# A change to a kernel

A Trainium2 kernel in Tile for eight cores. Each change is traced through the code before it is run; then its result is given, and at the end why.

## The inputs

From the reference program:

~~~python
kernel_name = 'mk_adaln_ffn_d1_seqx_r4_41576d'
~~~

The reference program's inputs, by name, type and shape, before any split over the cores:

~~~text
x: bfloat16 [2, 1024, 256]
cond_1024: bfloat16 [2, 256]
L0_cond_Wx: bfloat16 [256, 256]
L0_cond_Wh: bfloat16 [256, 256]
L0_cond_b: bfloat16 [256]
L0_ffn_shared_w1: bfloat16 [1024, 256]
L0_ffn_shared_w2: bfloat16 [256, 1024]
L0_ffn_experts_w1: bfloat16 [8, 1024, 256]
L0_ffn_experts_w2: bfloat16 [8, 256, 1024]
L0_ffn_gate_w: bfloat16 [8, 256]
~~~

## The kernel

This version passes the check below. Lines that stand in the diff are not repeated here, as marked.

~~~python
from concourse import mybir, bass
from concourse.masks import make_identity
ACT = mybir.ActivationFunctionType
ALU = mybir.AluOpType
# ... lines 5 to 17 stand in the diff
        "L0_ffn_experts_w1": (AXES, None, None),
        "L0_ffn_experts_w2": (AXES, None, None),
        "L0_ffn_shared_w1": (AXES, None),
        "L0_ffn_shared_w2": (None, AXES),
    }
def kernel(tc, ins, outs):
    nc = tc.nc
    out = outs[0][:, :, :].flatten_outer_dims()
    x = ins["x"][:, :, :].flatten_outer_dims()
    G8 = [list(range(8))]
    pid = nc.sync.partition_id()
    pid_v = nc.vector.partition_id()
# ... lines 30 to 50 stand in the diff
        wh = cp.tile([128, 2, 256], BF, name="wh")
        cond = cp.tile([1, 256], BF, name="cond")
        auxw = cp.tile([65, 256], BF, name="auxw")
        gw = cp.tile([8, 256], BF, name="gw")
        w1n = [cp.tile([128, 4, 256], BF, name=f"w1n{i}") for i in range(2)]
# ... lines 56 to 191 stand in the diff
                if s > 0:
                    for m in range(2):
# ... lines 194 to 201 stand in the diff
                    hprev = lambda k, hn=hn: hn[:, k, :]
                nc.scalar.activation(dst, t[:, :, r * NCH:(r + 1) * NCH], ACT.Tanh)
                for f in fill.get(s, []):
                    f()
                if s >= 10 and b2:
                    b2.pop(0)()
        with tc.collective(replica_groups=G8, shared_outs=[srecv[:], wrecv[:]], sems=5) as cc:
            cc.remote_dma_broadcast_einops(srecv[:], ssend[:], remote_sem=cc.sems[4], repeat="R p f -> S p R f")
            for j in range(4):
                cc.remote_dma_broadcast_einops(wrecv[:, :, j, :], wsend[:, j, :], remote_sem=cc.sems[j], repeat="R p f -> S p R f")
# ... lines 212 to 311 stand in the diff
                for e2 in range(2):
# ... lines 313 to 322 stand in the diff
                    for e2 in range(2):
                        e = 2 * ep + e2
                        for i in range(2):
                            for k in range(2):
                                nc.tensor.matmul(p[:, e2, i, :], lhsT=wrecv[:, e, j, k * 256 + i * 128:k * 256 + (i + 1) * 128], rhs=xe[:, k, e, :], start=(k == 0), stop=(k == 1))
                    a = wp.tile([128, 2, 2, 128], BF, name="a")
# ... lines 329 to 341 stand in the diff
~~~

## The check

Each version is built for the chip and then run in the instruction-level simulator with its race detector on. The run must end, and the outputs must be finite and agree with the reference within bounds. A version can fail by a data race, a semaphore race, a deadlock, NaN or inf, wrong values, a read of memory that it has not written, or a refusal by the build. The simulator fills memory that was never written with NaN and refuses most reads of bytes that still belong to an earlier tile. Tile gives a tile its slot at its first write; tiles of one tag take their slots in the order in which the code first writes them, while other ready work may be reordered; a deadlock over slots is found when the kernel is built. The race detector takes semaphore waits and drains, with what follows from them, as order. Queue order serves between TensorE's matmuls and transposes, except in the row-tile case below; on another engine it does not order a compute instruction's write after an earlier compute instruction's read, whatever the distance. It also counts as data races, when nothing orders them, two engines on one PSUM bank and 32-partition quadrant, reads included; two matmuls from different row tiles of one tiling mode into one bank and quadrant; and two Pool instructions in which different Q7 cores both read or both write the same 16 partitions, the cores being counted from each operand's start partition. A wait on an engine's compute instruction covers its earlier compute instructions. Most reads of SBUF or PSUM bytes last written under another tensor's name are refused, padding included.

## Change 1, to the kernel above

~~~diff
--- before.py
+++ after.py
@@ -5,13 +5,17 @@
 BF = mybir.dt.bfloat16
 HF = mybir.dt.float16
 F32 = mybir.dt.float32
+U32 = mybir.dt.uint32
 AXES = ("core_a", "core_b", "hbm")
 L = 8
+HL = L // 2
 W = 16
-NCH = 33
+NTOK = 256
+NC = NTOK // L
+NCH = NC + 1
 HALO = W + L
-NTOK = 256
-NX = HALO + NTOK
+HC = HALO // L
+NXC = HC + NC
 def input_shard_spec():
     return {
         "cond_1024": ("core_a", None),
@@ -30,21 +34,10 @@
     with (
         tc.sbuf_pool(name="c", bufs=1) as cp,
         tc.sbuf_pool(name="w", bufs=3) as wp,
+        tc.psum_pool(name="p1", bufs=3) as p1p,
+        tc.psum_pool(name="pm", bufs=1) as pmp,
         tc.manual_schedule(engines={mybir.EngineType.PE, mybir.EngineType.Activation}),
     ):
-        ident = cp.tile([128, 128], BF, name="ident")
-        make_identity(nc, ident[:])
-        identH = cp.tile([128, 128], HF, name="identH")
-        nc.gpsimd.tensor_copy(identH[:], ident[:])
-        iota = cp.tile([128, 128], HF, name="iota")
-        nc.gpsimd.iota(iota[:], [[1, 128]], base=0, channel_multiplier=0, allow_small_or_imprecise_dtypes=True)
-        ones = cp.tile([128, 128], BF, name="ones")
-        nc.gpsimd.memset(ones[:], 1.0)
-        upper = cp.tile([128, 128], BF, name="upper")
-        nc.gpsimd.affine_select(out=upper[:], in_=ones[:], compare_op=ALU.is_gt, fill=0.0, base=0, pattern=[[1, 128]], channel_multiplier=-1)
-        warm = cp.tile([128, 1], F32, name="warm")
-        nc.vector.memset(warm[:], 0.0)
-        nc.scalar.activation(warm[:], warm[:], ACT.Silu)
         xn = cp.tile([128, 2, 256], BF, name="xn")
         xh = cp.tile([HALO, 256], BF, name="xh")
         wx = cp.tile([128, 2, 256], BF, name="wx")
@@ -56,136 +49,200 @@
         w2n = [cp.tile([128, 2, 512], BF, name=f"w2n{i}") for i in range(2)]
         s1n = cp.tile([128, 256], BF, name="s1n")
         s2n = cp.tile([128, 2, 128], BF, name="s2n")
+        warm = cp.tile([128, 1], F32, name="warm")
+        dz = cp.tile([128, 512], BF, name="dz")
+        nc.vector.memset(warm[:], 0.0)
+        nc.vector.memset(dz[:], 0.0)
         nc.vector.memset(auxw[:], 0.0)
         nc.sync.dma_start(out=xn[:], in_=x[bass.ds(pid * NTOK, NTOK), :].rearrange("(n p) d -> p n d", p=128))
         hstart = nc.sync.snap((pid * NTOK + 2048 - HALO) % 2048, min_val=0, max_val=2048 - HALO)
         nc.sync.dma_start(out=xh[:], in_=x[bass.ds(hstart, HALO), :])
+        nc.scalar.dma_start(out=wx[:], in_=ins["L0_cond_Wx"][:, :].rearrange("(k p) h -> p k h", p=128))
+        nc.scalar.dma_start(out=wh[:], in_=ins["L0_cond_Wh"][:, :].rearrange("(k p) h -> p k h", p=128))
         nc.scalar.dma_start(out=cond[:], in_=ins["cond_1024"][:, :])
-        nc.scalar.dma_start(out=wh[:], in_=ins["L0_cond_Wh"][:, :].rearrange("(k p) h -> p k h", p=128))
-        nc.scalar.dma_start(out=wx[:], in_=ins["L0_cond_Wx"][:, :].rearrange("(k p) h -> p k h", p=128))
         nc.scalar.dma_start(out=auxw[0:1, :], in_=ins["L0_cond_b"][:].unsqueeze(0))
-        nc.scalar.dma_start(out=s1n[:], in_=ins["L0_ffn_shared_w1"][:, :])
-        nc.scalar.dma_start(out=s2n[:], in_=ins["L0_ffn_shared_w2"][:, :].rearrange("(k p) h -> p k h", p=128))
+        nc.scalar.activation(warm[:], warm[:], ACT.Silu)
+        nc.sync.dma_start(out=s1n[:], in_=ins["L0_ffn_shared_w1"][:, :])
+        nc.sync.dma_start(out=s2n[:], in_=ins["L0_ffn_shared_w2"][:, :].rearrange("(k p) h -> p k h", p=128))
         for i in range(2):
             nc.sync.dma_start(out=w1n[i][:], in_=ins["L0_ffn_experts_w1"][0, i * 512:(i + 1) * 512, :].rearrange("(n p) d -> p n d", p=128))
             nc.sync.dma_start(out=w2n[i][:], in_=ins["L0_ffn_experts_w2"][0, :, i * 512:(i + 1) * 512].rearrange("(k p) h -> p k h", p=128))
         nc.sync.dma_start(out=gw[:], in_=ins["L0_ffn_gate_w"][:, :])
+        ident = cp.tile([128, 128], BF, name="ident")
+        make_identity(nc, ident[:])
+        identH = cp.tile([128, 128], HF, name="identH")
+        nc.gpsimd.tensor_copy(identH[:], ident[:])
+        iota8 = cp.tile([128, 8], HF, name="iota8")
+        nc.gpsimd.iota(iota8[:], [[1, 8]], base=0, channel_multiplier=0, allow_small_or_imprecise_dtypes=True)
+        iotaE = cp.tile([128, 128, 4], HF, name="iotaE")
+        nc.gpsimd.iota(iotaE[:], [[1, 128], [0, 4]], base=-1024, channel_multiplier=0, allow_small_or_imprecise_dtypes=True)
+        ones = cp.tile([128, 128], BF, name="ones")
+        nc.gpsimd.memset(ones[:], 1.0)
+        upper0 = cp.tile([128, 128], BF, name="upper0")
+        nc.gpsimd.affine_select(out=upper0[:], in_=ones[:], compare_op=ALU.is_gt, fill=0.0, base=0, pattern=[[1, 128]], channel_multiplier=-1)
+        upper = cp.tile([128, 128], BF, name="upper")
+        nc.gpsimd.affine_select(out=upper[:], in_=upper0[:], compare_op=ALU.not_equal, fill=-1024.0, base=0, pattern=[[1, 128]], channel_multiplier=-1)
         tbl = cp.tile([128, 8], F32, name="tbl")
         nc.vector.memset(tbl[:], 1.0)
         nc.vector.memset(tbl[:, 0:1], 0.0)
         nc.vector.memset(tbl[:, 4:5], 0.0)
         msk = cp.tile([128, 1], F32, name="msk")
-        nc.vector.tensor_copy(msk[:], tbl[:, bass.ds(pid_v, 1)])
-        aux = cp.tile([65, 288], BF, name="aux")
-        nc.vector.memset(aux[:], 0.0)
-        nc.vector.memset(aux[0:1, HALO:NX], 1.0)
-        nc.vector.tensor_copy(aux[0:1, 0:HALO], msk[0:1, 0:1].broadcast_to([1, HALO]))
-        for r in (32, 64):
-            nc.vector.tensor_scalar(aux[r:r + 1, HALO:HALO + 1], msk[r:r + 1, :], -1.0, 1.0, op0=ALU.mult, op1=ALU.add)
-        xT = cp.tile([128, 2, 288], BF, name="xT")
-        gwT = cp.tile([128, 2, 8], BF, name="gwT")
+        onec = cp.tile([1, 1], BF, name="onec")
+        nc.vector.memset(onec[:], 1.0)
         condT = cp.tile([128, 2, 65], BF, name="condT")
         nc.vector.memset(condT[:], 0.0)
-        H = cp.tile([128, 2, 264], HF, name="H")
-        hz = cp.tile([128, 2, NCH], HF, name="hz")
-        nc.vector.memset(hz[:], 0.0)
+        aux = cp.tile([65, 2, NXC, HL], BF, name="aux")
+        nc.vector.memset(aux[:], 0.0)
+        nc.vector.memset(aux[0:1, :, HC:, :], 1.0)
+        nc.vector.tensor_copy(msk[:], tbl[:, bass.ds(pid_v, 1)])
+        nc.vector.tensor_copy(aux[0:1, :, 0:HC, :], msk[0:1, 0:1].unsqueeze(2).unsqueeze(3).broadcast_to([1, 2, HC, HL]))
+        for r in (32, 64):
+            nc.vector.tensor_scalar(aux[r:r + 1, 0, HC, 0:1], msk[r:r + 1, :], -1.0, 1.0, op0=ALU.mult, op1=ALU.add)
+        xT = cp.tile([128, 2, 2, NXC, HL], BF, name="xT")
+        gwT = cp.tile([128, 2, 8], BF, name="gwT")
+        H = cp.tile([128, 2, 2, NCH, HL], HF, name="H")
         hwarm = cp.tile([128, 2, NCH], HF, name="hwarm")
         ssend = cp.tile([128, 512], BF, name="ssend")
         wsend = cp.tile([128, 4, 1024], BF, name="wsend")
         srecv = cp.tile([128, 8, 512], BF, name="srecv")
         wrecv = cp.tile([128, 8, 4, 1024], BF, name="wrecv")
         osend = cp.tile([128, 2, 256], BF, name="osend")
-        orecv = cp.tile([128, 8, 2, 256], BF, name="orecv")
-        with (
-            tc.psum_pool(name="pt", bufs=2) as ptp,
-            tc.psum_pool(name="px", bufs=2) as pxp,
-            tc.psum_pool(name="pm", bufs=1) as pmp,
-        ):
-            pc = pmp.tile([128, 512], F32, name="pc")
-            onec = cp.tile([1, 1], BF, name="onec")
-            nc.vector.memset(onec[:], 1.0)
-            for k in range(2):
-                nc.tensor.matmul(pc[:, k:k + 1], lhsT=cond[:, k * 128:(k + 1) * 128], rhs=onec[:], start=True, stop=True)
-            for r in (32, 64):
-                nc.vector.tensor_copy(condT[:, :, r], pc[:, 0:2])
-            pch = pmp.tile([65, 256], F32, name="pch", tag="pc")
-            for k in range(2):
-                nc.tensor.matmul(pch[:], lhsT=condT[:, k, :], rhs=wh[:, k, :], start=(k == 0), stop=(k == 1))
-            nc.vector.tensor_copy(auxw[32:33, :], pch[32:33, :])
-            hi64 = cp.tile([65, 256], BF, name="hi64")
-            nc.vector.tensor_copy(hi64[64:65, :], pch[64:65, :])
-            nc.vector.tensor_tensor(auxw[64:65, :], pch[64:65, :], hi64[64:65, :], op=ALU.subtract)
-            px = ptp.tile([128, 1024], BF, name="pt")
-            for k in range(2):
-                nc.tensor.transpose(px[:, k * 32:k * 32 + HALO], xh[:, k * 128:(k + 1) * 128], ident[0:HALO, 0:HALO])
-            for k in range(2):
-                for n in range(2):
-                    nc.tensor.transpose(px[:, 64 + k * 256 + n * 128:64 + k * 256 + (n + 1) * 128], xn[:, n, k * 128:(k + 1) * 128], ident[:])
-            nc.vector.tensor_scalar(xT[:, :, 0:HALO], px[:, 0:64].rearrange("p (k t) -> p k t", k=2)[:, :, 0:HALO], msk[:, 0:1], None, op0=ALU.mult)
-            nc.vector.tensor_copy(xT[:, :, HALO:NX], px[:, 64:576].rearrange("p (k t) -> p k t", k=2))
-            nc.vector.memset(xT[:, :, NX:], 0.0)
-            state = {}
-            def job_shared():
-                p = ptp.tile([128, 1024], BF, name="pt")
+        orecv = cp.tile([128, 2, 8, 256], BF, name="orecv")
+        dps = pmp.tile([128, 512], F32, name="dps", tag="pm")
+        for i in range(7):
+            nc.tensor.matmul(dps[:], lhsT=dz[:, 0:128], rhs=dz[:], start=True, stop=True)
+        px = p1p.tile([128, 1024], BF, name="pxt", tag="p1")
+        for n in range(2):
+            for k in range(2):
+                nc.tensor.transpose(px[:, n * 256 + k * 128:n * 256 + (k + 1) * 128], xn[:, n, k * 128:(k + 1) * 128], ident[:])
+            for k in range(2):
+                (nc.vector.tensor_copy if n == 0 else nc.scalar.copy)(xT[:, k, :, HC + n * NC // 2:HC + (n + 1) * NC // 2, :], px[:, n * 256 + k * 128:n * 256 + (k + 1) * 128].rearrange("p (c n l) -> p n c l", n=2, l=HL))
+        for k in range(2):
+            nc.tensor.transpose(px[:, 512 + k * 32:512 + k * 32 + HALO], xh[:, k * 128:(k + 1) * 128], ident[0:HALO, 0:HALO])
+        for k in range(2):
+            nc.vector.tensor_scalar(xT[:, k, :, 0:HC, :], px[:, 512 + k * 32:512 + k * 32 + HALO].rearrange("p (c n l) -> p n c l", n=2, l=HL), msk[:, 0:1], None, op0=ALU.mult)
+        pc = pmp.tile([128, 512], F32, name="pc", tag="pm")
+        for k in range(2):
+            nc.tensor.matmul(pc[:, k:k + 1], lhsT=cond[:, k * 128:(k + 1) * 128], rhs=onec[:], start=True, stop=True)
+        for r in (32, 64):
+            nc.vector.tensor_copy(condT[:, :, r], pc[:, 0:2])
+        pch = pmp.tile([65, 256], F32, name="pch", tag="pm")
+        for k in range(2):
+            nc.tensor.matmul(pch[:], lhsT=condT[:, k, :], rhs=wh[:, k, :], start=(k == 0), stop=(k == 1))
+        nc.vector.tensor_copy(auxw[32:33, :], pch[32:33, :])
+        hi64 = cp.tile([65, 256], BF, name="hi64")
+        nc.vector.tensor_copy(hi64[64:65, :], pch[64:65, :])
+        nc.vector.tensor_tensor(auxw[64:65, :], pch[64:65, :], hi64[64:65, :], op=ALU.subtract)
+        state = {}
+        def job_shared():
+            p = p1p.tile([128, 1024], BF, name="pts", tag="p1")
+            for k in range(2):
+                nc.tensor.transpose(p[:, k * 128:(k + 1) * 128], s1n[:, k * 128:(k + 1) * 128], ident[:])
+            for k in range(2):
+                nc.tensor.transpose(p[:, 256 + k * 128:256 + (k + 1) * 128], s2n[:, k, :], ident[:])
+            nc.vector.tensor_copy(ssend[:], p[:, 0:512])
+        def job_w(j, half):
+            def f():
+                if half == 0:
+                    state[j] = p1p.tile([128, 1024], BF, name="ptw", tag="p1")
+                    for k in range(2):
+                        for i in range(2):
+                            nc.tensor.transpose(state[j][:, k * 256 + i * 128:k * 256 + (i + 1) * 128], w1n[j // 2][:, 2 * (j % 2) + i, k * 128:(k + 1) * 128], ident[:])
+                else:
+                    p = state[j]
+                    for i in range(2):
+                        for k in range(2):
+                            nc.tensor.transpose(p[:, 512 + i * 256 + k * 128:512 + i * 256 + (k + 1) * 128], w2n[j // 2][:, k, (2 * (j % 2) + i) * 128:(2 * (j % 2) + i + 1) * 128], ident[:])
+                    nc.vector.tensor_copy(wsend[:, j, :], p[:])
+            return f
+        def job_gate():
+            p = p1p.tile([128, 1024], BF, name="ptg", tag="p1")
+            for k in range(2):
+                nc.tensor.transpose(p[:, k * 8:(k + 1) * 8], gw[:, k * 128:(k + 1) * 128], ident[0:8, 0:8])
+            nc.vector.tensor_copy(gwT[:], p[:, 0:16].rearrange("p (k e) -> p k e", k=2))
+        lg = cp.tile([128, 2, 8], F32, name="lg")
+        m8 = cp.tile([128, 2, 8], F32, name="m8")
+        ix = cp.tile([128, 2, 8], U32, name="ix")
+        oh = cp.tile([128, 2, 2, 8], BF, name="oh")
+        posb = cp.tile([128, 2, 8], HF, name="posb")
+        htok = cp.tile([128, 2, 256], HF, name="htok")
+        acts = cp.tile([128, 8, NC, 2, HL], BF, name="acts")
+        P = cp.tile([128, 2, 2, 128, 4], HF, name="P")
+        def hsl(k, n):
+            return H[:, k, n, 1:, :].rearrange("p c l -> p (c l)")
+        def logits(n):
+            p = p1p.tile([128, 8], F32, name="pl", tag="p1")
+            for k in range(2):
+                nc.tensor.matmul(p[:], lhsT=hsl(k, n), rhs=gwT[:, k, :], start=(k == 0), stop=(k == 1))
+            nc.vector.tensor_copy(lg[:, n, :], p[:])
+            nc.vector.max(m8[:, n, :], lg[:, n, :])
+            nc.vector.max_index(ix[:, n, :], m8[:, n, :], lg[:, n, :])
+            nc.vector.tensor_tensor(oh[:, n, :, :], iota8[:].unsqueeze(1).broadcast_to([128, 2, 8]), ix[:, n, 0:2].unsqueeze(2).broadcast_to([128, 2, 8]), op=ALU.is_equal)
+        def tok(n):
+            p = p1p.tile([128, 256], HF, name="pht", tag="p1")
+            for k in range(2):
+                nc.tensor.transpose(p[:, k * 128:(k + 1) * 128], hsl(k, n), identH[:])
+            nc.scalar.copy(htok[:, n, :], p[:])
+        def slots(n):
+            p = p1p.tile([128, 8], F32, name="pp", tag="p1")
+            for j in range(2):
+                if n == 1:
+                    nc.tensor.matmul(p[:], lhsT=ones[:], rhs=oh[:, 0, j, :], start=(j == 0), stop=False)
+            for j in range(2):
+                nc.tensor.matmul(p[:], lhsT=upper[:], rhs=oh[:, n, j, :], start=(n == 0 and j == 0), stop=(j == 1))
+            nc.vector.tensor_copy(posb[:, n, :], p[:])
+            for eh in range(2):
+                nc.vector.tensor_tensor(P[:, n, eh, :, :], iotaE[:], posb[:, n, 4 * eh:4 * eh + 4].unsqueeze(1).broadcast_to([128, 128, 4]), op=ALU.is_equal)
+        def shared1(n, i2):
+            p = p1p.tile([128, 2, 128], F32, name="ps", tag="p1")
+            for i in range(2):
                 for k in range(2):
-                    nc.tensor.transpose(p[:, k * 128:(k + 1) * 128], s1n[:, k * 128:(k + 1) * 128], ident[:])
-                for k in range(2):
-                    nc.tensor.transpose(p[:, 256 + k * 128:256 + (k + 1) * 128], s2n[:, k, :], ident[:])
-                nc.vector.tensor_copy(ssend[:], p[:, 0:512])
-            def job_w(j, half):
-                def f():
-                    if half == 0:
-                        state[j] = ptp.tile([128, 1024], BF, name="pt")
-                        for k in range(2):
-                            for i in range(2):
-                                nc.tensor.transpose(state[j][:, k * 256 + i * 128:k * 256 + (i + 1) * 128], w1n[j // 2][:, 2 * (j % 2) + i, k * 128:(k + 1) * 128], ident[:])
-                    else:
-                        p = state[j]
-                        for i in range(2):
-                            for k in range(2):
-                                nc.tensor.transpose(p[:, 512 + i * 256 + k * 128:512 + i * 256 + (k + 1) * 128], w2n[j // 2][:, k, (2 * (j % 2) + i) * 128:(2 * (j % 2) + i + 1) * 128], ident[:])
-                        nc.vector.tensor_copy(wsend[:, j, :], p[:])
-                return f
-            def job_gate():
-                p = ptp.tile([128, 1024], BF, name="pt")
-                for k in range(2):
-                    nc.tensor.transpose(p[:, k * 8:(k + 1) * 8], gw[:, k * 128:(k + 1) * 128], ident[0:8, 0:8])
-                nc.vector.tensor_copy(gwT[:], p[:, 0:16].rearrange("p (k e) -> p k e", k=2))
-            xv = xT[:].rearrange("p k (c l) -> p k l c", l=8)
-            av = aux[:].rearrange("p (c l) -> p l c", l=8)
-            Hv = H[:].rearrange("p k (c l) -> p k l c", l=8)
+                    nc.tensor.matmul(p[:, i, :], lhsT=srecv[:, 2 * i2 + i, k * 128:(k + 1) * 128], rhs=hsl(k, n), start=(k == 0), stop=(k == 1))
+            nc.scalar.activation(acts[:, 2 * i2:2 * i2 + 2, :, n, :], p[:].rearrange("p i (c l) -> p i c l", l=HL), ACT.Silu)
+        with tc.psum_pool(name="px", bufs=2) as pxp:
             groups = {}
             def bulk_parts(q, cuts):
                 t = pxp.tile([128, 2, 512], F32, name="px")
                 groups[q] = t
                 parts = []
                 for lo, hi in zip(cuts[:-1], cuts[1:]):
+                    n, a, b = lo // HL, lo % HL, lo % HL + hi - lo
                     for m in range(2):
-                        def part(m=m, lo=lo, hi=hi):
+                        def part(m=m, lo=lo, hi=hi, n=n, a=a, b=b):
                             o = t[:, m, lo * NCH:hi * NCH].rearrange("p (l c) -> p l c", c=NCH)
                             ms = slice(m * 128, (m + 1) * 128)
                             for k in range(2):
-                                nc.tensor.matmul(o, lhsT=wx[:, k, ms], rhs=xv[:, k, lo:hi, q:q + NCH], start=(k == 0 and lo == 0), stop=False, skip_group_check=True)
-                            nc.tensor.matmul(o, lhsT=auxw[:, ms], rhs=av[:, lo:hi, q:q + NCH], start=False, stop=True, skip_group_check=True)
+                                nc.tensor.matmul(o, lhsT=wx[:, k, ms], rhs=xT[:, k, n, q:q + NCH, a:b].rearrange("p c l -> p l c"), start=(k == 0 and lo == 0), stop=False, skip_group_check=True)
+                            nc.tensor.matmul(o, lhsT=auxw[:, ms], rhs=aux[:, n, q:q + NCH, a:b].rearrange("p c l -> p l c"), start=False, stop=True, skip_group_check=True)
                         parts.append(part)
                 return parts
             fill = {}
-            parts = bulk_parts(0, [0, 2, 5, 8])
+            def add(s, f):
+                fill.setdefault(s, []).append(f)
+            parts = bulk_parts(0, [0, 2, 4, 8])
             parts[0]()
             parts[1]()
-            fill[0] = parts[2:4]
-            fill[2] = parts[4:6]
-            fill[1] = [job_shared]
+            add(0, parts[2])
+            add(0, parts[3])
+            add(1, parts[4])
+            add(2, parts[5])
+            add(2, job_shared)
             b1 = bulk_parts(1, [0, 4, 8])
-            b2 = []
             for i, p in enumerate(b1):
-                fill.setdefault(3 + i, []).append(p)
+                add(3 + i, p)
             seq = [job_w(j, h) for j in range(4) for h in range(2)] + [job_gate]
             for i, p in enumerate(seq):
-                fill.setdefault(3 + i, []).append(p)
+                add(4 + i, p)
+            s0 = W + HL
+            add(s0, lambda: logits(0))
+            add(s0, lambda: tok(0))
+            for i in range(4):
+                add(s0 + i, lambda i=i: shared1(0, i))
+            add(s0 + 2, lambda: slots(0))
+            b2 = []
             hprev = None
             for s in range(W + L):
-                q, r = divmod(s, 8)
+                q, r = divmod(s, L)
                 if s == 9:
                     b2 = bulk_parts(2, [0, 4, 8])
                 t = groups[q]
@@ -194,8 +251,9 @@
                         for k in range(2):
                             nc.tensor.matmul(t[:, m, r * NCH:(r + 1) * NCH], lhsT=wh[:, k, m * 128:(m + 1) * 128], rhs=hprev(k), start=False, stop=True, skip_group_check=True)
                 if s >= W:
-                    dst = Hv[:, :, s - W, :]
-                    hprev = lambda k, s=s: Hv[:, k, s - W, :]
+                    n, a = divmod(r, HL)
+                    dst = H[:, :, n, :, a]
+                    hprev = lambda k, n=n, a=a: H[:, k, n, :, a]
                 else:
                     hn = hwarm if s == W - 1 else wp.tile([128, 2, NCH], HF, name="hn")
                     dst = hn[:]
@@ -212,100 +270,57 @@
             cc.wait_inc(cc.sems[4], 16, acquire=[srecv[:]])
             for j in range(4):
                 cc.wait_inc(cc.sems[j], 16, acquire=[wrecv[:, :, j, :]])
-        with (
-            tc.psum_pool(name="po", bufs=1) as pop,
-            tc.psum_pool(name="py", bufs=1) as pyp,
-            tc.psum_pool(name="p1", bufs=3) as p1p,
-        ):
-            hsl = lambda k, n: H[:, k, 8 + n * 128:8 + (n + 1) * 128]
-            rhs = lambda k: H[:, k, 8:264]
-            pl = p1p.tile([128, 2, 8], F32, name="pl", tag="p1")
-            for n in range(2):
-                for k in range(2):
-                    nc.tensor.matmul(pl[:, n, :], lhsT=hsl(k, n), rhs=gwT[:, k, :], start=(k == 0), stop=(k == 1))
-            pht = p1p.tile([128, 2, 256], HF, name="pht", tag="p1")
-            for n in range(2):
-                for k in range(2):
-                    nc.tensor.transpose(pht[:, n, k * 128:(k + 1) * 128], hsl(k, n), identH[:])
-            lg = cp.tile([128, 2, 8], F32, name="lg")
-            nc.vector.tensor_copy(lg[:], pl[:])
-            m8 = cp.tile([128, 2, 8], F32, name="m8")
-            ix = cp.tile([128, 2, 8], mybir.dt.uint32, name="ix")
-            for n in range(2):
-                nc.vector.max(m8[:, n, :], lg[:, n, :])
-            for n in range(2):
-                nc.vector.max_index(ix[:, n, :], m8[:, n, :], lg[:, n, :])
-            ixf = cp.tile([128, 2, 2], F32, name="ixf")
-            nc.vector.tensor_copy(ixf[:], ix[:, :, 0:2])
-            mka = cp.tile([128, 2, 8], BF, name="mka")
-            mask = cp.tile([128, 2, 8], BF, name="mask")
-            maskf = cp.tile([128, 2, 8], F32, name="maskf")
-            for n in range(2):
-                nc.vector.tensor_scalar(mka[:, n, :], iota[:, 0:8], ixf[:, n, 0:1], None, op0=ALU.is_equal)
-                nc.vector.scalar_tensor_tensor(mask[:, n, :], iota[:, 0:8], ixf[:, n, 1:2], mka[:, n, :], op0=ALU.is_equal, op1=ALU.add)
-            nc.vector.tensor_copy(maskf[:], mask[:])
-            htok = cp.tile([128, 2, 256], HF, name="htok")
-            nc.vector.tensor_copy(htok[:], pht[:])
-            acts = cp.tile([128, 8, 256], BF, name="acts")
-            def shared1(n2):
-                p = p1p.tile([128, 2, 256], F32, name="ps", tag="p1")
-                for i in range(2):
-                    for k in range(2):
-                        nc.tensor.matmul(p[:, i, :], lhsT=srecv[:, 2 * n2 + i, k * 128:(k + 1) * 128], rhs=rhs(k), start=(k == 0), stop=(k == 1))
-                nc.scalar.activation(acts[:, 2 * n2:2 * n2 + 2, :], p[:], ACT.Silu)
-            shared1(0)
-            shared1(1)
-            pp = p1p.tile([128, 2, 8], F32, name="pp", tag="p1")
-            nc.tensor.matmul(pp[:, 0, :], lhsT=upper[:], rhs=mask[:, 0, :], start=True, stop=True)
-            nc.tensor.matmul(pp[:, 1, :], lhsT=ones[:], rhs=mask[:, 0, :], start=True, stop=False)
-            nc.tensor.matmul(pp[:, 1, :], lhsT=upper[:], rhs=mask[:, 1, :], start=False, stop=True)
-            pos = cp.tile([128, 2, 8], F32, name="pos")
-            nc.vector.tensor_copy(pos[:], pp[:])
-            P = cp.tile([128, 2, 8, 128], HF, name="P")
-            for e in range(8):
-                for n in range(2):
-                    nc.vector.tensor_scalar(P[:, n, e, :], iota[:], pos[:, n, e:e + 1], maskf[:, n, e:e + 1], op0=ALU.is_equal, op1=ALU.mult)
-            shared1(2)
-            shared1(3)
-            xe = cp.tile([128, 2, 8, 128], HF, name="xe")
-            def gather(eh, k):
-                p = p1p.tile([128, 4, 128], F32, name="pg", tag="p1")
-                for n in range(2):
-                    nc.tensor.matmul(p[:], lhsT=htok[:, n, k * 128:(k + 1) * 128], rhs=P[:, n, 4 * eh:4 * eh + 4, :], start=(n == 0), stop=(n == 1))
-                (nc.vector.tensor_copy if k == 0 else nc.scalar.copy)(xe[:, k, 4 * eh:4 * eh + 4, :], p[:])
-            po = pop.tile([128, 2, 256], F32, name="po")
+        with tc.psum_pool(name="py", bufs=1, reuse_waits="tile") as pyp:
+            logits(1)
+            tok(1)
+            po = pmp.tile([128, 2, 256], F32, name="po", tag="pm")
             def shared2(n):
                 for h in range(8):
-                    nc.tensor.matmul(po[:, n, :], lhsT=acts[:, h, n * 128:(n + 1) * 128], rhs=srecv[:, h, 256:512], start=(n == 0 and h == 0), stop=False, skip_group_check=True)
+                    nc.tensor.matmul(po[:, n, :], lhsT=acts[:, h, n * NC // 2:(n + 1) * NC // 2, :, :].rearrange("p c n l -> p (c n l)"), rhs=srecv[:, h, 256:512], start=(n == 0 and h == 0), stop=False, skip_group_check=True)
+                nc.tensor.matmul(po[:, n, :], lhsT=ident[:], rhs=xn[:, n, :], start=False, stop=False, skip_group_check=True)
+            shared1(1, 0)
+            shared1(1, 1)
+            slots(1)
+            shared1(1, 2)
+            shared1(1, 3)
             shared2(0)
-            gather(0, 0)
-            gather(0, 1)
+            xe = cp.tile([128, 2, 8, 128], HF, name="xe")
+            def gather(ep):
+                p = p1p.tile([128, 2, 2, 128], F32, name="pg", tag="p1")
+                for n in range(2):
+                    for k in range(2):
+                        nc.tensor.matmul(p[:, k, :, :], lhsT=htok[:, n, k * 128:(k + 1) * 128], rhs=P[:, n, ep // 2, :, 2 * (ep % 2):2 * (ep % 2) + 2].rearrange("p s e -> p e s"), start=(n == 0 and k == 0), stop=(n == 1), skip_group_check=True)
+                nc.vector.tensor_copy(xe[:, 0, 2 * ep:2 * ep + 2, :], p[:, 0, :, :])
+                nc.scalar.copy(xe[:, 1, 2 * ep:2 * ep + 2, :], p[:, 1, :, :])
+            gather(0)
+            gather(1)
             shared2(1)
-            gather(1, 0)
-            gather(1, 1)
             th = cp.tile([128, 2, 1], F32, name="th")
             nc.vector.tensor_tensor(th[:], m8[:, :, 0:1], m8[:, :, 1:2], op=ALU.subtract)
             nc.scalar.activation(th[:], th[:], ACT.Tanh, scale=0.5)
             g12 = cp.tile([128, 2, 2], F32, name="g12")
             nc.vector.tensor_scalar(g12[:, :, 0:1], th[:], 0.5, 0.5, op0=ALU.mult, op1=ALU.add)
             nc.vector.tensor_scalar(g12[:, :, 1:2], th[:], -0.5, 0.5, op0=ALU.mult, op1=ALU.add)
-            gate = cp.tile([128, 2, 8], F32, name="gate")
-            gt2 = cp.tile([128, 2, 8], F32, name="gt2")
-            for n in range(2):
-                nc.vector.tensor_scalar(gate[:, n, :], iota[:, 0:8], ixf[:, n, 0:1], g12[:, n, 0:1], op0=ALU.is_equal, op1=ALU.mult)
-                nc.vector.tensor_scalar(gt2[:, n, :], iota[:, 0:8], ixf[:, n, 1:2], g12[:, n, 1:2], op0=ALU.is_equal, op1=ALU.mult)
-            nc.vector.tensor_add(gate[:], gate[:], gt2[:])
-            Pg = cp.tile([128, 2, 8, 128], HF, name="Pg")
-            G = cp.tile([128, 8, 2, 128], HF, name="G")
+            gt1 = cp.tile([128, 2, 8], F32, name="gt1")
+            gate = cp.tile([128, 2, 8], HF, name="gate")
+            for n in range(2):
+                nc.vector.tensor_scalar(gt1[:, n, :], oh[:, n, 0, :], g12[:, n, 0:1], None, op0=ALU.mult)
+                nc.vector.scalar_tensor_tensor(gate[:, n, :], oh[:, n, 1, :], g12[:, n, 1:2], gt1[:, n, :], op0=ALU.mult, op1=ALU.add)
+            gs = cp.tile([128, 8], F32, name="gs")
+            G = cp.tile([128, 8, NC, 2, HL], HF, name="G")
+            def slot_gates():
+                p = p1p.tile([128, 8], F32, name="pgs", tag="p1")
+                for e in range(8):
+                    for n in range(2):
+                        nc.tensor.matmul(p[:, e:e + 1], lhsT=P[:, n, e // 4, :, e % 4], rhs=gate[:, n, e:e + 1], start=(e == 0 and n == 0), stop=(n == 1), skip_group_check=True)
+                nc.vector.tensor_copy(gs[:], p[:])
             def combine_weights(eh):
-                for e in range(4 * eh, 4 * eh + 4):
-                    for n in range(2):
-                        nc.vector.tensor_scalar(Pg[:, n, e, :], iota[:], pos[:, n, e:e + 1], gate[:, n, e:e + 1], op0=ALU.is_equal, op1=ALU.mult)
                 p = p1p.tile([128, 4, 2, 128], HF, name="pgt", tag="p1")
                 for e in range(4):
                     for n in range(2):
-                        nc.tensor.transpose(p[:, e, n, :], Pg[:, n, 4 * eh + e, :], identH[:])
-                nc.vector.tensor_copy(G[:, 4 * eh:4 * eh + 4, :, :], p[:])
+                        nc.tensor.transpose(p[:, e, n, :], P[:, n, eh, :, e], identH[:])
+                for e in range(4):
+                    nc.vector.tensor_scalar(G[:, 4 * eh + e, :, :, :].rearrange("p c n l -> p n c l"), p[:, e, :, :].rearrange("p n (c l) -> p n c l", l=HL), gs[:, 4 * eh + e:4 * eh + e + 1], None, op0=ALU.mult)
             y = [pyp.tile([128, 2, 256], F32, name=f"y{i}") for i in range(4)]
             yb = cp.tile([128, 8, 256], BF, name="yb")
             def w2(j, ep, a):
@@ -313,10 +328,18 @@
                     for i in range(2):
                         nc.tensor.matmul(y[ep][:, e2, :], lhsT=a[:, e2, i, :], rhs=wrecv[:, 2 * ep + e2, j, 512 + i * 256:512 + (i + 1) * 256], start=(j == 0 and e2 == 0 and i == 0), stop=(j == 3 and i == 1), skip_group_check=True)
                 if j == 3:
-                    nc.vector.tensor_copy(yb[:, 2 * ep:2 * ep + 2, :], y[ep][:])
+                    nc.vector.tensor_copy(yb[:, 2 * ep, :], y[ep][:, 0, :])
+                    (nc.scalar.copy if ep == 3 else nc.vector.tensor_copy)(yb[:, 2 * ep + 1, :], y[ep][:, 1, :])
+            def combine(ep, n):
+                for e in (2 * ep, 2 * ep + 1):
+                    nc.tensor.matmul(po[:, n, :], lhsT=G[:, e, n * NC // 2:(n + 1) * NC // 2, :, :].rearrange("p c n l -> p (c n l)"), rhs=yb[:, e, :], start=False, stop=(e == 7), skip_group_check=True)
             pend = None
             for j in range(4):
                 for ep in range(4):
+                    if j == 0 and ep in (1, 2):
+                        gather(ep + 1)
+                    if (j, ep) == (1, 0):
+                        slot_gates()
                     if j == 1 and ep in (1, 3):
                         combine_weights(ep // 2)
                     p = p1p.tile([128, 2, 2, 128], F32, name="pw", tag="p1")
@@ -329,13 +352,20 @@
                     nc.scalar.activation(a[:], p[:], ACT.Silu)
                     if pend:
                         w2(*pend)
+                    if j == 3 and ep >= 2:
+                        for n in range(2):
+                            combine(ep - 2, n)
                     pend = (j, ep, a)
             w2(*pend)
             for n in range(2):
-                for e in range(8):
-                    nc.tensor.matmul(po[:, n, :], lhsT=G[:, e, n, :], rhs=yb[:, e, :], start=False, stop=(e == 7), skip_group_check=True)
-                nc.vector.tensor_tensor(osend[:, n, :], po[:, n, :], xn[:, n, :], op=ALU.add)
-        with tc.collective(replica_groups=G8, shared_outs=[orecv[:]], sems=1) as cc:
-            cc.remote_dma_broadcast_einops(orecv[:], osend[:], remote_sem=cc.sems[0], repeat="R p n d -> S p R n d")
-            cc.wait_inc(cc.sems[0], 16, acquire=[orecv[:]])
-        nc.sync.dma_start(out=out.rearrange("(r n p) d -> p (r n) d", r=8, p=128), in_=orecv[:].rearrange("p r n d -> p (r n) d"))
+                combine(2, n)
+            for n in range(2):
+                combine(3, n)
+                (nc.vector.tensor_copy if n == 0 else nc.scalar.copy)(osend[:, n, :], po[:, n, :])
+        with tc.collective(replica_groups=G8, shared_outs=[orecv[:]], sems=2) as cc:
+            for n in range(2):
+                cc.remote_dma_broadcast_einops(orecv[:, n, :, :], osend[:, n, :], remote_sem=cc.sems[n], repeat="R p d -> S p R d")
+            for n in range(2):
+                cc.wait_inc(cc.sems[n], 16, acquire=[orecv[:, n, :, :]])
+        for n in range(2):
+            nc.sync.dma_start(out=out.rearrange("(r n p) d -> n p r d", r=8, n=2)[n], in_=orecv[:, n, :, :])
~~~

### Trace

1. Hunks, in order.
   - Constants: `HL=4`, `NC=32`, `NCH=33`, `HC=3`, `NXC=35`.
   - Pools: `p1` (3 buffers) and `pm` (1) now live from the start. The constant tiles move, and `iota8`, `iotaE`, `upper0` and a new `upper` appear.
   - Loads: DMAs are reordered between the scalar and sync queues. `dz` feeds seven warm-up matmuls into `dps`.
   - Layouts: `xT`, `aux` and `H` become [.., half n, chunk c, l].
   - Jobs: `logits`, `tok` and `slots` become functions, and `shared1` now takes a half n. Their n=0 calls are placed in `fill` at steps 20 to 23.
   - Step loop: `dst` and `hprev` index the new `H`.
   - After the first collective: n=1 calls, `gather(ep)`, `slot_gates`, a new G, and `combine` interleaved into the expert loop.
   - Tail: `orecv` is [128,2,8,256], with two semaphores and two output stores.

2. PSUM space. `p1` tiles are at most [128,1024] BF or [128,2,2,128] F32, both 2 KiB, so 3 banks. `pm` takes 1 bank. `px` holds [128,2,512] F32, which is 4 KiB, times 2, so 4 banks. The total is 8. `py` opens after `px` has closed and takes y0 to y3 at one bank each, again 8. It fits.

3. Layout of `xT`. For n=0 the write goes to chunks 3 to 18 from `px[:, 0:256]`; for n=1, chunks 19 to 34 from `px[:, 256:512]`. The rearrange `p (c n l) -> p n c l` gives [128,2,16,4] on both sides. The halo writes chunks 0 to 2 from 24 columns. All 35 chunks are written. With q=2 the read is `2:35`, which ends exactly at `NXC`.

4. Does a cut cross a half? The cuts [0,2,4,8] give (n,a,b) = (0,0,2), (0,2,4), (1,0,4); [0,4,8] gives (0,0,4), (1,0,4). No cut crosses. The old [0,2,5,8] would have, and it was changed. `start` is true only for lo=0, once per bank m, so the later ranges find clear bits and overwrite, as the Trainium skill's PSUM page describes for groups on disjoint columns.

5. Bulk timing. Group 0: parts 2 and 3 run at s=0 and are needed at s=2; parts 4 and 5 run at s=1 and 2 and are needed at s=4. Group 1 runs at s=3 to 6 and is needed at s=8. Group 2 takes group 0's slot, is first written at s=10 and done by s=13, and is needed at s=16. Group 0 is last read at s=7. This is in order.

6. `aux`. The whole tile is zeroed, then row 0 is filled in both halves. Rows 32 and 64 are set at [0, HC, 0:1], which is token 24, the old `HALO`. The rows match `auxw` rows 0, 32 and 64.

7. `H`. At s=16 to 19, r=0 to 3, so n=0 and a=0..3. At s=20 to 23, n=1. `hsl(k, n)` takes chunks 1 to 32, 128 contiguous columns. The fill at s=20 runs after that step's Tanh and reads only n=0, complete since s=19. `gwT` comes from `job_gate`, the ninth entry of `seq`, at s=12. `logits(0)` and `tok(0)` at s=20 therefore have written operands.

8. `shared1` in the fill: the lines are
   `add(s0 + i, lambda i=i: shared1(0, i))`
   with s0 = 16+4 = 20, so the calls run at s=20, 21, 22, 23. The loop is `for s in range(W + L)`, with s up to 23, and `for f in fill.get(s, [])` runs each one inside it. Inside, the matmul uses `lhsT=srecv[:, 2 * i2 + i, k * 128:(k + 1) * 128]`. Who has written `srecv` by then?

9. `srecv` is declared by `srecv = cp.tile([128, 8, 512], BF, name="srecv")`, and no memset of it is printed. Its only writer is `cc.remote_dma_broadcast_einops(srecv[:], ssend[:], ...)`, and the acquire is `cc.wait_inc(cc.sems[4], 16, acquire=[srecv[:]])`. Both stand in `with tc.collective(...)` at eight spaces, while the step loop is inside `with tc.psum_pool(name="px", ...)` at the same eight. So the collective follows the whole loop in code order.
   The collective lines fall between two hunks: before-lines 194 to 212 map to after-lines 251 to 270, a shift that grows only by the one line added in `dst`. Nothing moved the collective upward.

10. Could scheduling save it? `manual_schedule` names PE, so its instructions keep code order, and dependencies follow the order of code: a read coded before the write is a write-after-read, so the write is made to come after it. The matmuls at s=20 therefore have no producer. `job_shared` at s=2 fills only `ssend`, which is the source and a different tile. In the earlier version all `shared1` calls stood after the collective; the change moved the four n=0 calls ahead of the data they need. All 8 blocks of `srecv` columns 0:256 are read before any write. The tile has no first write, hence no slot, at that point. This happens on every schedule.

11. What form does it take? Here a read of `srecv` before its first write is a read of never-written memory. If a build somehow gave it an address, the bytes would be NaN-filled. If instead the build tied the read to a slot that only the later collective grants, a cycle is conceivable. The first form is the direct one.

12. Routing. `upper` has -1024 on the diagonal and 1 above it, and 0 below. A chosen token gets (earlier count) - 1024; `iotaE` runs -1024 to -897. An unchosen token has a count of 0 or more and matches nothing. All are exact in fp16. For n=1 the `ones` matmul with j=0 starts the group; for n=0, `upper` with j=0 does. This closes.

13. `acts` and G. `shared1` writes [128,2,32,4] per half, and `shared2` reads `acts[:, h, n*16:(n+1)*16, :, :]`, 128 tokens back in original order, matching `xn[:, n, :]`, now added through the identity matmul. G is written as [n,c,l], and `combine` reads it the same way. This closes.

14. `slot_gates` clears the bank once at e=0, n=0; later columns overwrite, then add. `gather` likewise starts once and covers k=0 and 1 on disjoint columns. The `combine` order for `po` starts after `shared2`, with no further start. `y[ep - 2]` is copied into `yb` before `combine(ep - 2, n)` at j=3, ep>=2. No fault shows here.

15. Tail. The out view "(r n p) d -> n p r d" indexed by n gives [128,8,256], matching `orecv[:, n]`, with one semaphore per half. This closes.

16. Weighing. The layout and bank work holds. One fault is certain on every schedule: `shared1(0, 0..3)` reads `srecv` before the collective writes it. The forecast is a read of never-written memory, with NaN or a build deadlock as the less direct forms.

Verdict before the run: it reads memory that it has not written, or goes out of bounds (chance of passing: 4 in 100).

### Result

The version read memory that it had not written, or went out of bounds.

~~~text
concourse.bass_interp.WorkerFailure: Worker process crashed during simulation: 1 (exit code 1), 2 (exit code 1), 3 (exit code 1), 4 (exit code 1), 5 (exit code 1), 6 (exit code 1), 7 (exit code 1), 8 (exit code 1)
Worker 1 raised RuntimeError: Attempt to read data for sbuf tensor srecv_185 (id: 39) accessed memory that's uninitialized
(The other workers' errors are in this exception's `raised`, and on stderr.)
~~~

## Trying a fix

Steps 8 to 10 found it: the uninitialized `srecv_185` is tile `srecv`, read by `shared1(0, i)` from `add(s0 + i, ...)`. Those four calls must follow the collective that fills `srecv`; moving only them keeps the other early n=0 work. No other printed call has this slip.

~~~diff
--- before.py
+++ after.py
@@ -237,6 +237,4 @@
             add(s0, lambda: logits(0))
             add(s0, lambda: tok(0))
-            for i in range(4):
-                add(s0 + i, lambda i=i: shared1(0, i))
             add(s0 + 2, lambda: slots(0))
             b2 = []
@@ -279,4 +277,6 @@
                     nc.tensor.matmul(po[:, n, :], lhsT=acts[:, h, n * NC // 2:(n + 1) * NC // 2, :, :].rearrange("p c n l -> p (c n l)"), rhs=srecv[:, h, 256:512], start=(n == 0 and h == 0), stop=False, skip_group_check=True)
                 nc.tensor.matmul(po[:, n, :], lhsT=ident[:], rhs=xn[:, n, :], start=False, stop=False, skip_group_check=True)
+            for i in range(4):
+                shared1(0, i)
             shared1(1, 0)
             shared1(1, 1)
~~~

All eight `shared1` calls now follow the broadcast and the declared wait on `cc.sems[4]`, so each read of `srecv` waits for 16. They still precede `shared2(0)`, so `acts` is complete. PSUM stays at 8 banks, and each `ps` tile is freed by its Silu, so three `p1` buffers suffice. The remaining risk is a fault in the new routing, gates or combine that the crash hid; recounting the shapes and group starts shows none. Chance of passing: 86 in 100.

The patched version passed the check.

The run confirms that nothing else in the change fails the check once the four calls follow the collective; it was not run on a chip. The patch cures the fault. It gives up the overlap of the n=0 `shared1` calls with steps 20 to 23. The code shows another place to mend: the collective itself could be coded in the step loop after the last `job_w` at step 11.

## Why change 1 failed

The deciding rule is that an acquire makes this core's later reads and writes of the buffers it names wait for the count, and does not hold the reads coded before it. Before the change, every `shared1` call stood after `cc.wait_inc(cc.sems[4], 16, acquire=[srecv[:]])`, so each read was held until the data had landed. The change coded four of them ahead of both the sends and the acquire, so nothing held their reads.

A chip would be harmed as well: by the code, the early matmuls would use whatever bytes lay in `srecv`, and wrong numbers would follow (not run).

The trace in hindsight. Steps 8 and 9 decided it: fill step 20, the single writer, and the collective standing after the loop. Step 13 is wrong that `combine` reads G "the same way" as it is written: G is written through a `p n c l` view, while `combine` reads `p c n l -> p (c n l)`, which is token order, so the layout still closes. On step 10's "hence no slot, at that point": the message reports a read of an `srecv` that has an id and was reached in simulation, so the build gave it a place. Step 11's open doubt, a build cycle or NaN, is settled by that message: neither came first. Step 9 rested on lines between hunks, which the kernel listing prints. The patched version leaves the collective where it was, and its pass agrees with that position.

To carry over. When work is moved ahead into an earlier loop, check for each operand received from other cores that the collective's sends and its acquire are coded before the new reading place, because the acquire holds only later accesses.
